# A change to a kernel

A Trainium2 kernel in Tile. Each change is traced through the code before it is run; then its result is given, and at the end why.

## The inputs

From the reference program:

~~~python
kernel_name = 'mk_conv_seq_d2_conv_nchw1024_94f0dd'
~~~

The reference program's inputs, by name, type and shape:

~~~text
x: float32 [4, 1024, 32, 32]
L0_conv_w_qkv: float32 [3072, 1024]
L0_conv_b_qkv: float32 [3072]
L0_conv_q_norm_w: float32 [1024]
L0_conv_k_norm_w: float32 [1024]
L0_conv_w_proj: float32 [1024, 1024]
L0_conv_norm_out_w: float32 [1024]
L1_conv_w1: float32 [256, 1024, 1, 1]
L1_conv_b1: float32 [256]
L1_conv_g1: float32 [256]
L1_conv_be1: float32 [256]
L1_conv_w2: float32 [256, 256, 3, 3]
L1_conv_b2: float32 [256]
L1_conv_g2: float32 [256]
L1_conv_be2: float32 [256]
L1_conv_w3: float32 [1024, 256, 1, 1]
L1_conv_b3: float32 [1024]
L1_conv_g3: float32 [1024]
L1_conv_be3: float32 [1024]
L1_conv_residual_scale: float32 [1]
~~~

## The kernel

This version passes the check below. Parts that the changes do not touch are left out, as marked.

~~~python
from collections import deque
from contextlib import ExitStack
import numpy as np
import concourse.bass as bass
import concourse.tile as tile
from concourse import mybir
from concourse.masks import make_identity
from concourse._compat import with_exitstack
F32 = mybir.dt.float32
AF = mybir.ActivationFunctionType
ALU = mybir.AluOpType
AX = mybir.AxisListType
PSUM = bass.MemoryType.PSUM
DRAM = bass.MemoryType.DRAM
P = 128
B, C, H, W = 4, 1024, 32, 32
N = H * W
NT = C // P
HD = 64
NHP = C // (2 * HD)
CH = 512
NCH = N // CH
FB = P
NFB = C // FB
PL = 256
NPT = PL // P
EPS_RMS = 1e-6
EPS_BN = 1e-5
WQ, WK, WV, WP, W1 = 0, NFB, 2 * NFB, 3 * NFB, 4 * NFB
_COLS = [
# ... lines 31 to 34 left out
COL = {}
# ... lines 36 to 39 left out
NVEC = _at
SWAP = [i ^ 1 for i in range(32)]
NH = NT // 2
NG = NT // 2
QH = P // 4
SUMS = ("S2", "S1", "S3", "S4")
OUTER = ("A11", "A12", "S2", "S3", "S1", "S4", "A22")
TARGET = ("22", "11", "12", "21", "22", "12", "21")
QT = CH // 2
DEN_MIN, DEN_MAX = 1e-9, 1e15
@with_exitstack
def layers_kernel(ctx, tc, x, wblk, w2, w3, vecs, cos, sin, out):
    nc = tc.nc
    flag = ctx.enter_context(tc.tile_pool(name="flag", bufs=1))
    bad = flag.tile([1, 1], mybir.dt.int32, name="bad")
    program(tc, x, wblk, w2, w3, vecs, cos, sin, out, bad)
    shifted = nc.values_load(bad[0:1, 0:1], min_val=0, max_val=P)
    with tc.If(shifted > 0):
        program(tc, x, wblk, w2, w3, vecs, cos, sin, out, None)
@with_exitstack
def program(ctx, tc, x, wblk, w2, w3, vecs, cos, sin, out, bad):
# ... lines 61 to 63 left out
    const = ctx.enter_context(tc.tile_pool(name=f"const{u}", bufs=1))
    dram = ctx.enter_context(tc.tile_pool(name=f"dram{u}", bufs=1, space=DRAM))
    x1d = dram.tile([NT, P, B * N], F32, name=f"x1d{u}")
    h1d = dram.tile([NPT, P, B * N], F32, name=f"h1d{u}")
    ones = const.tile([P, P], F32, name="ones")
    nc.vector.memset(ones, 1.0)
    halves = const.tile([P, QH], F32, name="halves")
# ... lines 71 to 73 left out
    eps_rms = const.tile([P, 1], F32, name="eps_rms")
    nc.vector.memset(eps_rms, EPS_RMS)
    eps_q = const.tile([P, 1], F32, name="eps_q")
    nc.vector.memset(eps_q, HD * EPS_RMS)
    eps_bn = const.tile([P, 1], F32, name="eps_bn")
    nc.vector.memset(eps_bn, EPS_BN)
    vec = const.tile([P, NVEC], F32, name="vec")
    nc.gpsimd.dma_start(vec, vecs)
    def col(name, i=0):
        return vec[:, COL[name] + i : COL[name] + i + 1]
    wqk = const.tile([P, NT], F32, name="wqk")
# ... lines 85 to 87 left out
    wqk_other = const.tile([P, NT], F32, name="wqk_other")
    nc.vector.stream_shuffle(wqk_other, wqk, SWAP)
    alpha = const.tile([P, 1], F32, name="alpha")
    sp = [const.tile([P, 1], F32, name=f"sp{i}") for i in range(5)]
# ... lines 92 to 105 left out
    h2stats = const.tile([P, NPT, B * NCH, nc.vector.BN_STATS_DIM], F32, name="h2stats")
    h1stats = const.tile([P, NPT, B * NCH, nc.vector.BN_STATS_DIM], F32, name="h1stats")
    wd = dram.tile([4 * NG, len(SUMS), P, NH * P], F32, name=f"wd{u}")
    wd2 = dram.tile([4, len(OUTER), len(SUMS), P, CH], F32, name=f"wd2{u}")
    dens = dram.tile([P, CH], F32, name=f"dens{u}")
    inv_d = dram.tile([3 * B, N], F32, name=f"inv_d{u}")
    norms_done = list(range(3 * B))
    with tc.tile_pool(name=f"st{u}", bufs=2) as st, ExitStack() as s:
        tp = s.enter_context(tc.tile_pool(name=f"tp{u}", bufs=1))
        kp = s.enter_context(tc.tile_pool(name=f"kp{u}", bufs=1))
        wring = s.enter_context(tc.tile_pool(name=f"wring{u}", bufs=8))
        tmp = s.enter_context(tc.tile_pool(name=f"tmp{u}", bufs=4))
        big = s.enter_context(tc.tile_pool(name=f"big{u}", bufs=3))
        acc = s.enter_context(tc.tile_pool(name=f"acc{u}", bufs=2))
        inner = s.enter_context(ExitStack())
        kv = inner.enter_context(tc.tile_pool(name=f"kv{u}", bufs=1))
        xp = inner.enter_context(tc.tile_pool(name=f"xp{u}", bufs=1))
        cosT = tp.tile([P, N], F32, tag="cos", name="cosT")
        sinT = tp.tile([P, N], F32, tag="sin", name="sinT")
        def load_tables(queue):
            for i in range(2):
                queue.dma_start(sinT[i::2, :], sin[1 - i :: 2, :])
            queue.dma_start(cosT, cos)
        ident = None
        if bad is None:
            ident = kv.tile([P, P], F32, name="ident")
# ... lines 132 to 136 left out
        def psum_for(stage):
            open_pools.close()
            psum.clear()
            sizes = {
                "proj": [("o1", [P, CH], 4), ("o2", [P, CH], 4)],
                "att": [("sc", [P, 2, CH], 3), ("cx", [P, 2, CH], 1)],
            }[stage]
            for name, shape, bufs in sizes:
                pool = open_pools.enter_context(
                    tc.tile_pool(name=f"{name}{u}{nc.next_id()}", bufs=bufs, space=PSUM, reuse_waits="tile")
                )
                psum[name] = (pool, shape)
        def bank(kind, name):
            pool, shape = psum[kind]
            return pool.tile(shape, F32, tag=kind, name=name)
        def temp(name):
            return tmp.tile([P, CH], F32, tag="tmp", name=name)
        def big_temp(name):
            return big.tile([P, N], F32, tag="big", name=name)
        def load_x(b, c, rows=range(NT), queue=nc.sync):
            for i in rows:
                queue.dma_start(xs[b][:, i, half[c]], x[b, i * P : (i + 1) * P, half[c]])
        def chunk(name):
            return wring.tile([P, NH, P], F32, tag="w", name=name)
        def flat(t):
            return t.rearrange("p a b -> p (a b)")
        def block(base, f, ih, name):
            t = chunk(f"w_{name}")
            nc.sync.dma_start(flat(t), wblk[base + f][:, ih * NH * P : (ih + 1) * NH * P])
            return t
# ... lines 167 to 179 left out
        TT = 0.21
        later, waiting = [], deque()
        pace = {"at": 0, "room": 0.0, "hold": False, "tables": 0.0}
        def spend(cost):
            pace["room"] -= cost
        def after(n, step):
            later.append((pace["at"] + n, step))
        def product_done(share=1.0):
            pace["at"] += share
            pace["room"] = min(pace["room"] + share, 1.2)
            due = [s for at, s in sorted(later, key=lambda e: e[0]) if at <= pace["at"]]
            later[:] = [(at, s) for at, s in later if at > pace["at"]]
            for step in due:
                step()
            while waiting and pace["room"] > 0 and not pace["hold"]:
                next_waiting()
        def next_waiting():
            cost, step = waiting.popleft()
            spend(cost)
            step()
        def rest(leave=0):
            while later or len(waiting) > leave:
                product_done()
        def sums(ts, bs, i):
            at, low = slice(i, i + 2), slice(i + NH, i + NH + 2)
            b11, b12, b21, b22 = (bs[:, r, h] for r in (at, low) for h in half)
            t1, t2, t4 = (t[:, at, :] for t in ts)
            nc.vector.tensor_tensor(t1, b12, b11, ALU.subtract)
            nc.vector.tensor_tensor(t2, b22, t1, ALU.subtract)
            nc.vector.tensor_tensor(b12, b22, b12, ALU.subtract)
            nc.vector.tensor_tensor(t4, b21, t2, ALU.subtract)
        def queue_sums(ts, bs):
            for i in range(0, NH, 2):
                waiting.append((7 * TT, lambda i=i: sums(ts, bs, i)))
        def project(b, base, bs, ts, outs, bias, squares, tag, w1=None):
            right = {
# ... lines 216 to 220 left out
            def product(o, w, name, first, last):
                r = right[name]
                for i in range(NH):
                    nc.tensor.matmul(
                        o, w[:, i, :], r(i), start=first and i == 0, stop=last and i == NH - 1,
                        skip_group_check=True,
                    )
            def take(out, o, c):
                if c is None:
                    nc.scalar.copy(out, o)
                else:
                    nc.scalar.activation(out, o, AF.Identity, bias=col(bias, c))
            def add(out, o, c):
                spend(TT)
                nc.vector.scalar_tensor_tensor(out, o, col(bias, c), out, ALU.add, ALU.add)
            def add_sbuf(out, t):
                spend(TT)
                nc.vector.tensor_tensor(out, t, out, ALU.add)
# ... lines 239 to 282 left out
        def quarters(of, ob, tb, oq, tq, tokens=False):
            if tokens:
                return of[:, 4 * tb + 2 * tq : 4 * tb + 2 * tq + 2, ob * CH + oq * QT : ob * CH + (oq + 1) * QT]
            return of[:, 4 * ob + 2 * oq : 4 * ob + 2 * oq + 2, tb * CH + tq * QT : tb * CH + (tq + 1) * QT]
        def quarter(t, base, k, oq, iq, queue=nc.sync):
            ob, ih = {"A11": (0, 0), "A12": (0, 1), "A22": (1, 1)}.get(OUTER[k], (None, None))
            if ob is None:
                at = base // NT * NG + 2 * oq
                src = wd[at : at + 2, SUMS.index(OUTER[k]), :, iq * QT : (iq + 1) * QT]
            else:
                at = base + ob * NG + 2 * oq
                src = wblk[at : at + 2][:, :, ih * CH + iq * QT : ih * CH + (iq + 1) * QT]
            queue.dma_start(t.rearrange("p (g f) -> p g f", g=2), src.rearrange("g p f -> p g f"))
        def prepare(which, base, k, alloc, queue):
            a11, a12, a21, a22 = a = alloc(f"pre_{which}_{k}")
            for i, t in enumerate(a):
                quarter(t, base, k, i // 2, i % 2, queue)
            def make():
                nc.vector.tensor_tensor(a22, a21, a22, ALU.add)
                nc.vector.tensor_tensor(a21, a11, a21, ALU.subtract)
                nc.vector.tensor_tensor(a11, a22, a11, ALU.subtract)
                nc.vector.tensor_tensor(a12, a12, a11, ALU.subtract)
                for m, t in enumerate((a11, a22, a21, a12)):
                    nc.gpsimd.dma_start(wd2[which, k, m], t)
            return make
# ... lines 308 to 312 left out
            def make():
                nc.vector.tensor_tensor(a22, a21, a22, ALU.add)
                nc.vector.tensor_tensor(a21, a11, a21, ALU.subtract)
                nc.vector.tensor_tensor(a11, a22, a11, ALU.subtract)
                nc.vector.tensor_tensor(a12, a12, a11, ALU.subtract)
                for o, t in enumerate((a11, a22, a21, a12)):
                    nc.gpsimd.dma_start(wd[base // NT * NG + g, o], t)
            return make
        def stay(tile, g):
            return lambda name: [tile[:, 2 * o + g // 2, half[g % 2]] for o in (0, 3, 2, 1)]
# ... lines 323 to 328 left out
            def make():
                nc.vector.tensor_tensor(a22, a21, a22, ALU.add)
                nc.vector.tensor_tensor(a21, a11, a21, ALU.subtract)
                nc.vector.tensor_tensor(a11, a22, a11, ALU.subtract)
                nc.vector.tensor_tensor(a12, a12, a11, ALU.subtract)
                for m, t in enumerate((a11, a22, a21, a12)):
                    nc.gpsimd.dma_start(wd2[which, k, m].rearrange("p (g f) -> p g f", g=2), t)
            return make
        def pieces(name):
            return [flat(chunk(f"w_{name}_{i}")) for i in range(4)]
        def big_pieces(name):
            return [t[:, h] for t in (big_temp(f"{name}_{i}") for i in range(2)) for h in half]
        def inner_sums(right, room, k, part):
            t1, t2, t3, t4 = room(k)
            spend(2 * TT)
            if part == 0:
                nc.vector.tensor_tensor(t1, right(k, 0, 1), right(k, 0, 0), ALU.subtract)
                nc.vector.tensor_tensor(t2, right(k, 1, 1), t1, ALU.subtract)
            else:
                nc.vector.tensor_tensor(t3, right(k, 1, 1), right(k, 0, 1), ALU.subtract)
                nc.vector.tensor_tensor(t4, right(k, 1, 0), t2, ALU.subtract)
        ahead = []
        def project2(b, which, base, right, room, spare, first, dest, tokens, tag, ready):
            n, H2 = f"{tag}_{b}", 0.5
            w, banks_, t_ = {}, {}, {}
            def weights(k):
                w[k] = [chunk(f"w_{n}_{k}_{m}") for m in range(7)]
                for m, t in enumerate(w[k]):
                    if m in (0, 1, 6):
                        quarter(flat(t), base, k, m // 6, m and 1)
                    else:
                        nc.sync.dma_start(flat(t), wd2[which, k, m - 2])
            def mm(o, wt, r, first, last):
                wt = flat(wt).rearrange("p (g i f) -> p g i f", g=2, i=2)
                for q in range(2):
                    for i in range(2):
                        at = dict(start=first and q == 0 and i == 0, stop=last and q == 1 and i == 1)
                        if tokens:
                            nc.tensor.matmul(
                                o[:, q].rearrange("p (g f) -> p g f", g=2), r[:, i, q * P : (q + 1) * P],
                                wt[:, :, i, :], skip_group_check=True, **at,
                            )
                        else:
                            nc.tensor.matmul(o[:, q], wt[:, q, i, :], r[:, i, :], skip_group_check=True, **at)
            def b_(k, iq, tq):
                return right(k, iq, tq)
            def inner(k, part):
                t_[k] = room(k)
                inner_sums(right, room, k, part)
            def bank2(kind, name):
                return bank(kind, name).rearrange("p (q e) -> p q e", q=2)
            def target(k, oq, tq):
                ob, tb = (int(i) - 1 for i in TARGET[k])
                return quarters(dest, ob, tb, oq, tq, tokens)
            def part(k, oq, tq):
                return spare(k, oq, tq) if k > 4 else target(k, oq, tq)
            def add(out, a, b):
                spend(TT)
                nc.vector.tensor_tensor(out, a, b, ALU.add)
            def part_done(k, oq, tq):
                if k > 4:
                    add(target(k, oq, tq), target(k, oq, tq), part(k, oq, tq))
            def add_to(k, oq, tq, o):
                add(part(k, oq, tq), part(k, oq, tq), o)
                part_done(k, oq, tq)
            def whole(c, h):
                ob, tb = (int(i) - 1 for i in c)
                if tokens:
                    return dest[:, 4 * tb + 2 * h : 4 * tb + 2 * h + 2, ob * CH : (ob + 1) * CH]
                return dest[:, 4 * ob + 2 * h : 4 * ob + 2 * h + 2, half[tb]]
            def block_sum(c, other):
                for h in range(2):
                    spend(2 * TT)
                    nc.vector.tensor_tensor(whole(c, h), whole(c, h), whole(other, h), ALU.add)
            def outer_done(k):
                pairs = {1: ["11 22"], 2: ["12 22"], 3: ["21 12"], 4: ["12 22", "22 21"]}
                for pair in pairs.get(k, []):
                    block_sum(*pair.split())
                finished = {1: "11", 4: "22", 5: "12", 6: "21"}
                if k in finished:
                    ready(finished[k])
            def start(k):
                weights(k)
                o = banks_[k] = [bank2("o1", f"p1_{n}_{k}"), None, None]
                mm(o[0], w[k][0], b_(k, 0, 0), True, False)
                nc.scalar.copy(part(k, 0, 0), o[0])
                product_done(H2)
            def second(k):
                o = banks_[k][1] = bank2("o2", f"p2_{n}_{k}")
                mm(o, w[k][1], b_(k, 1, 0), True, True)
                after(2 * H2, lambda: add_to(k, 0, 0, o))
                product_done(H2)
# ... lines 421 to 426 left out
            for k in range(len(OUTER)):
                more = k + 1 < len(OUTER)
                pace["hold"] = tokens and not more
                o = banks_[k][0]
                mm(o, w[k][2], t_[k][1], False, False)
# ... lines 432 to 466 left out
        def qk_proj(b, base, bs, ts, bias, dst, tag, w1=None, two=None, bias_later=False):
            total = acc.tile([P, N], F32, tag="tot", name=f"sq{tag}_{b}")
            seen = set()
            def outs(g):
                return [dst[:, f, h] for f in (g, g + NG) for h in half]
            def squares(at, c, bias=None):
                bias = 0.0 if bias is None else bias
                if c not in seen:
                    seen.add(c)
                    nc.scalar.activation(total[:, half[c]], at, AF.Square, bias=bias)
                    return
                sq = temp(f"sq_{tag}_{b}")
                nc.scalar.activation(sq, at, AF.Square, bias=bias)
                def more():
                    spend(TT)
                    nc.vector.tensor_tensor(total[:, half[c]], total[:, half[c]], sq, ALU.add)
                after(0.5, more)
# ... lines 484 to 486 left out
            def ready(c):
                ob, tb = (int(i) - 1 for i in c)
                for i in range(NG):
                    f = ob * NG + i
                    def done(f=f):
                        at = dst[:, f, half[tb]]
                        if bias and not bias_later:
                            nc.scalar.activation(at, at, AF.Identity, bias=col(bias, f))
                        squares(at, tb, col(bias, f) if bias and bias_later else None)
                    after(0.5 * (i + 1), done)
            project2(b, two[0], base, *two[1:], dst, False, tag, ready)
            return total
        def operand(bs, ts):
            def right(k, iq, tq):
                name = OUTER[k]
                at = slice(2 * iq, 2 * iq + 2), slice(tq * QT, (tq + 1) * QT)
                if name in ("S2", "S1", "A22"):
                    return ts[{"S1": 0, "S2": 1, "A22": 2}[name]][:, at[0], at[1]]
                rb, tb = {"A11": (0, 0), "A12": (1, 0), "S3": (0, 1), "S4": (1, 1)}[name]
                return quarters(bs, rb, tb, iq, tq)
            return right
        def in_place(bs, ts, dest, tokens):
            right = operand(bs, ts)
            def room(k):
                e = [
                    quarters(dest, 1, 0, i, j, tokens) if k < 2 else right(0, i, j)
                    for i in range(2) for j in range(2)
                ]
                if k < 2:
                    e[3 - k] = quarters(dest, 0, 1, 1, 1 - k, tokens)
                    return e[0], e[1], e[2], e[3]
                return e[0], e[1], right(k, 0, 1), e[2 + k % 2]
            def spare(k, oq, tq):
                return right(1, k % 2, 1) if (oq, tq) == (0, 1) else right(1, oq, 0)
            return right, room, spare
        def beside(bs, ts, units, odd):
            def room(k):
                at = 8 + 4 * ((k + odd) % 2)
                return units[at : at + 4]
            def spare(k, oq, tq):
                return units[2 * (k % 2)] if (oq, tq) == (0, 1) else units[4 + 2 * oq]
            return operand(bs, ts), room, spare
        def inverse_rms(total, eps, scale, name, then):
            r = temp(f"rms_{name}")[:, :QT]
            row = inv_d[norms_done.pop(0)]
            def root():
                o = bank("o2" if name in ("q_0", "k_0") else "o1", f"ss_{name}")[:, :QT]
                for q in range(4):
                    nc.tensor.matmul(
                        o[q * QH : (q + 1) * QH, :], ones[:, :QH], total[:, q * QT : (q + 1) * QT],
                        start=True, stop=True,
                    )
                nc.scalar.activation(r, o, AF.Sqrt, bias=eps, scale=scale)
                after(0.5, invert)
            def invert():
                spend(3 * TT)
                nc.vector.reciprocal(r, r)
                nc.gpsimd.dma_start(row.rearrange("(q t) -> q t", q=4), r[::QH, :])
                nc.gpsimd.dma_start(total, row.partition_broadcast(P))
                after(2.5, then)
            after(4, root)
        def rope(b, dst, total, eps, scale, w, tag, biased=True):
            def tables():
                for t in (sinT, cosT):
                    nc.vector.tensor_tensor(t, t, total, ALU.mult)
            def turn(f):
                k, other = dst[:, f, :], big_temp(f"{tag}s_{b}_{f}")
                for i, (t, table) in enumerate(((other, sinT), (k, cosT))):
                    if w is not None:
                        nc.vector.scalar_tensor_tensor(t, k, w[i][:, f : f + 1], table, ALU.mult, ALU.mult)
                    elif biased:
                        nc.vector.tensor_tensor(t, k, table, ALU.mult)
                    else:
                        nc.vector.scalar_tensor_tensor(t, k, col("bq", f), table, ALU.add, ALU.mult)
                for i in range(2):
                    nc.gpsimd.dma_start(dst[i::2, f, :], other[1 - i :: 2, :], accum_op=ALU.add)
                if f == NT - 1 and (b, tag) != (B - 1, "k"):
                    load_tables(nc.gpsimd)
                    pace["tables"] = pace["at"] + 3.7
            def then():
                if pace["at"] < pace["tables"]:
                    after(pace["tables"] - pace["at"], then)
                    return
                waiting.append((4 * TT, tables))
                for f in range(NT):
                    waiting.append((4 * TT, lambda f=f: turn(f)))
            inverse_rms(total, eps, scale, f"{tag}_{b}", then)
        def shifts(q_all, k_all, n, hp, c):
            rows = []
            for j in range(2):
                d = slice(j * HD, (j + 1) * HD)
                row = temp(f"row_{n}_{j}")[0:1, :]
                for t in range(CH // P):
                    sc = bank("sc", f"sm_{n}_{j}_{t}")
                    q = q_all[d, hp, c * CH + t * P : c * CH + (t + 1) * P]
                    for kh in range(N // CH):
                        nc.tensor.matmul(sc[:, kh], q, k_all[d, hp, half[kh]], start=True, stop=True)
                    m = acc.tile([P, 1], F32, tag="m", name=f"m_{n}_{j}_{t}")
                    nc.vector.tensor_reduce(m, sc.rearrange("p a k -> p (a k)"), AX.X, ALU.max, negate=True)
                    o = bank("sc", f"mt_{n}_{j}_{t}")[:, 0]
                    nc.tensor.matmul(o[0:1, :P], m, ident, start=True, stop=True)
                    nc.vector.tensor_copy(row[:, t * P : (t + 1) * P], o[0:1, :P])
                rows.append(row)
            return rows
        def mean_of_v(q_all, c, hp, w, engine=nc.gpsimd):
            cx = q_all[:, hp, half[c]]
            nc.vector.tensor_tensor(cx, cx, w, ALU.mult)
            engine.tensor_scalar(cx, cx, col("bv", hp), None, ALU.add)
        def attention(b, c, q_all, k_all, v, probs_, late, ready, extra, slow, steps_in_all, load_parts, fold, then, own):
            at = half[c]
            sums_, contexts = [], []
            for hp in range(NHP):
                n = f"{b}_{c}_{hp}"
                rows = shifts(q_all, k_all, n, hp, c) if bad is None else None
                probs = []
                for t in range(N // P):
                    p = probs_[:, t]
                    sc = bank("sc", f"sc_{n}_{t}")
                    for keys in (low, high):
                        for j, d in enumerate((low, high)):
                            nc.tensor.matmul(
                                sc[keys, j], k_all[d, hp, t * P + keys.start : t * P + keys.stop], q_all[d, hp, at],
                                start=True, stop=bad is not None,
                            )
                    if bad is None:
                        for j in range(2):
                            nc.tensor.matmul(sc[:, j], ones[0:1, :], rows[j], start=False, stop=True)
                    nc.scalar.activation(p, sc, AF.Exp)
                    if t == (3 if b == 0 else 1) and late:
                        late.pop(0)()
                    if t in (5, 6) and biases:
                        biases.pop(0)()
                    if b == 0 and t == 2 and half_done and half_done[0][0] <= c * NHP + hp:
                        half_done.pop(0)[1]()
                    if t == 1:
                        if b == 0:
                            d_ = own[hp % 4 // 2][:, hp % 2 * 2 : hp % 2 * 2 + 2, :]
                        elif fold and hp % 2 == 0:
                            d_ = fold[hp // 4][:, hp % 4 // 2 * 2 : hp % 4 // 2 * 2 + 2, :]
                        else:
                            d_ = acc.tile([P, 2, CH], F32, tag="tot", name=f"den_{n}")
                    if t == 3:
                        load_parts()
                    if t == 1:
                        nc.vector.tensor_tensor(d_, probs[0], p, ALU.add)
                    elif t > 1:
                        nc.vector.tensor_tensor(d_, d_, p, ALU.add)
                    probs.append(p)
                if (c, hp) == (NCH - 1, NHP - 1):
                    then()
                o = bank("cx", f"cx_{n}")
                for t in range(N // P):
                    for j in range(2):
                        h0 = (2 * hp + j) * HD
                        for i, keys in enumerate((low, high)):
                            nc.tensor.matmul(
                                o[j * HD : (j + 1) * HD, i], v[keys, t, h0 : h0 + HD], probs[t][keys, j],
                                start=(t == 0), stop=(t == N // P - 1),
                            )
                cx = q_all[:, hp, at]
                nc.scalar.copy(cx, o[:, 0])
                if b == 0 and (c, hp) != (NCH - 1, NHP - 1):
                    other = temp(f"cx_{n}")
                    nc.scalar.copy(other, o[:, 1])
                    nc.gpsimd.dma_start(cx, other, accum_op=ALU.add)
                else:
                    contexts.append((cx, o[:, 1]))
                sums_.append(d_)
                if hp % 2 == min(b, 1) or (c, hp) == (NCH - 1, NHP - 1):
                    for r in ready:
                        if b > 0:
                            mean_of_v(q_all, *r)
                        elif (c, hp) == (NCH - 1, NHP - 1):
                            mean_of_v(q_all, *r, nc.vector)
                        else:
                            mean_and_bias(q_all, *r)
                    ready.clear()
                if fold:
                    halve(hp, d_, fold[hp // 4][:, hp % 4 // 2 * 2 : hp % 4 // 2 * 2 + 2, :])
                    if hp % 4 == 3:
                        eights.append((hp + 2, lambda n=n, hp=hp: sum_of_eight(b, n, hp, fold[hp // 4], ready)))
                if half_done and half_done[0][0] <= c * NHP + hp:
                    half_done.pop(0)[1]()
                if slow:
                    slow.pop(0)()
                if waiting:
                    next_waiting()
                slots = NCH * NHP - 1
                if extra and steps_in_all == 0 and hp > 0:
                    extra.pop(0)()
                for _ in range(len(extra) - -(-steps_in_all * max(slots - 1 - c * NHP - hp, 0) // slots) if steps_in_all else 0):
                    extra.pop(0)()
                if contexts:
                    nc.vector.tensor_tensor(contexts[0][0], *contexts.pop(0), ALU.add)
                if eights and eights[0][0] <= c * NHP + hp:
                    eights.pop(0)[1]()
                if hp % 2 == 0 or fold:
                    continue
                if (c, hp) == (NCH - 1, NHP - 1):
                    def last(ds=sums_):
                        last_inverses(b, c, hp, n, sums_of_four(n, ds), ready)
                    if b == 0:
                        after(0.5, last)
                    else:
                        last()
                else:
                    late.append(lambda n=n, hp=hp, ds=sums_: inverses(b, c, hp, n, sums_of_four(n, ds), ready))
                sums_ = []
        def sums_of_four(n, sums_):
            if n == f"0_{NCH - 1}_{NHP - 1}":
                dn = bank("o2", f"dn_{n}")
            else:
                dn = bank("sc", f"dn_{n}")[:, 0]
            for i, d_ in enumerate(sums_):
                for j in range(2):
                    q = slice((2 * i + j) * QH, (2 * i + j + 1) * QH)
                    nc.tensor.matmul(dn[q, :], ones[:, :QH], d_[:, j], start=True, stop=True)
            return dn
        half_done, eights, biases = [], [], []
        def mean_and_bias(q_all, c, hp, w):
            cx = q_all[:, hp, half[c]]
            nc.vector.tensor_tensor(cx, cx, w, ALU.mult)
            biases.append(lambda: nc.scalar.activation(cx, cx, AF.Identity, bias=col("bv", hp)))
        low, high = slice(0, P // 2), slice(P // 2, P)
        def halve(hp, d_, home):
            if hp % 2 == 0:
                nc.gpsimd.dma_start(home[low], home[high], accum_op=ALU.add)
            else:
                nc.gpsimd.dma_start(home[high], d_[high])
                nc.gpsimd.dma_start(home[high], d_[low], accum_op=ALU.add)
        def sum_of_eight(b, n, hp, home, ready):
            dn = bank("sc", f"dn_{n}")[:, 0]
            for i in range(4):
                nc.tensor.matmul(dn[i * QH : (i + 1) * QH, :], halves, home[:, i, :], start=True, stop=True)
            r = temp(f"rec_{n}")
            nc.scalar.copy(r, dn)
            k = 2 * b * NCH * NHP + 2 * (hp - 3)
            few, rows = to_few(n, k, 8, r[:: QH // 2, :])
            def invert():
                nc.vector.reciprocal(few, few)
                nc.sync.dma_start(rows, few)
                for i in range(2):
                    at = k + 4 * i
                    spread(0, hp - 2 + 2 * i, n + f"_{i}", ready, [dens[at : at + 2, :], dens[at + 2 : at + 4, :]])
            half_done.append((hp + 3, invert))
        def to_few(n, k, rows_, r):
            nc.sync.dma_start(dens[k : k + rows_, :], r)
            per = rows_ * CH // P
            few = st.tile([P, 8 * CH // P], F32, tag="few", name=f"few_{n}")[:, :per]
            rows = dens[k : k + rows_, :].rearrange("r (a t) -> (r a) t", t=per)
            nc.sync.dma_start(few, rows)
            return few, rows
        def inverses(b, c, hp, n, dn, ready):
            r = temp(f"rec_{n}")
            k = 2 * ((b * NCH + c) * NHP + hp - 1)
            nc.scalar.copy(r, dn)
            few, rows = to_few(n, k, 4, r[::QH, :])
            def invert():
                nc.vector.reciprocal(few, few)
                nc.sync.dma_start(rows, few)
                spread(c, hp, n, ready, [dens[k + j : k + j + 3 : 2, :] for j in range(2)])
            half_done.append((c * NHP + hp + 2 if b == 0 and (c, hp) != (NCH - 1, NHP - 3) else 0, invert))
        def last_inverses(b, c, hp, n, dn, ready):
            k = 2 * ((b * NCH + c) * NHP + hp - 1)
            r = temp(f"rec_{n}")
            nc.scalar.copy(r, dn)
            nc.vector.reciprocal(r, r)
            nc.gpsimd.dma_start(dens[k : k + 4, :], r[::QH, :])
            spread(c, hp, n, ready, [dens[k + j : k + j + 3 : 2, :] for j in range(2)], nc.gpsimd)
        def spread(c, hp, n, ready, rows, queue=nc.sync):
            w = big_temp(f"inv_{n}")
            for j in range(2):
                queue.dma_start(
                    w[j * HD : (j + 1) * HD, :].rearrange("p (i t) -> p i t", i=2), rows[j].partition_broadcast(HD)
                )
            for i in range(2):
                ready.append((c, hp - 1 + i, w[:, half[i]]))
        def o_norm(b, total, ys):
            def norm(f):
                y = ys[:, f, :]
                nc.vector.scalar_tensor_tensor(y, y, col("ow", f), total, ALU.mult, ALU.mult)
                nc.gpsimd.dma_start(x1d[f, :, b * N : (b + 1) * N], y)
            def then():
                waiting.extend([(2 * TT, lambda f=f: norm(f)) for f in range(NT)])
            inverse_rms(total, eps_rms, 1.0 / C, f"y_{b}", then)
        def last_norm(b, total, ys):
            def norm(f):
                y = ys[:, f, :]
                nc.vector.scalar_tensor_tensor(y, y, col("ow", f), total, ALU.mult, ALU.mult)
                nc.gpsimd.dma_start(y, x[b, f * P : (f + 1) * P, :], accum_op=ALU.add)
                if f == NT - 1:
                    for i in range(NT):
                        nc.gpsimd.dma_start(x1d[i, :, b * N : (b + 1) * N], ys[:, i, :])
            def then():
                waiting.extend([(2 * TT, lambda f=f: norm(f)) for f in range(NT)])
            inverse_rms(total, eps_rms, 1.0 / C, f"y_{b}", then)
        def conv1_weights(name):
            return [[block(W1, f, ih, f"c1_{name}_{f}_{ih}") for ih in range(2)] for f in range(NPT)]
        def conv1(b, f, c, w, ys, then=None):
            o = bank("o2", f"c1_{b}_{c}_{f}")
            for i in range(NT):
                ih, ii = divmod(i, NH)
                nc.tensor.matmul(
                    o, w[f][ih][:, ii, :], ys[:, i, half[c]], start=(i == 0), stop=(i == NT - 1)
                )
                if i == NH - 1:
                    product_done()
            h = temp(f"h1_{b}_{c}_{f}")
            nc.scalar.activation(h, o, AF.Identity, bias=col("b1", f))
            def done():
                keep_h1(b, f, c, h)
                if then is not None:
                    then()
            after(1, done)
            product_done()
        def keep_h1(b, f, c, h):
            nc.vector.bn_stats(h1stats[:, f, b * NCH + c, :], h)
            nc.sync.dma_start(h1d[f, :, b * N + c * CH : b * N + (c + 1) * CH], h)
        def conv1_sums(w):
            (a11, a12), (a21, a22) = w
            s2, s1, s3, s4 = (chunk(f"c1_{o}") for o in SUMS)
            nc.vector.tensor_tensor(s1, a21, a22, ALU.add)
            nc.vector.tensor_tensor(s2, s1, a11, ALU.subtract)
            nc.vector.tensor_tensor(s3, a11, a21, ALU.subtract)
            nc.vector.tensor_tensor(s4, a12, s2, ALU.subtract)
            return s2, s1, s3, s4
        def t_sums(ys, t1, t2, i, steps=range(4)):
            at, low = slice(i, i + 2), slice(i + NH, i + NH + 2)
            b11, b12, b21, b22 = (ys[:, r, h] for r in (at, low) for h in half)
            for out, p, q in [(t1, b12, b11), (t2, b22, t1), (b12, b22, b12), (b21, b21, t2)][steps[0] : steps[-1] + 1]:
                nc.vector.tensor_tensor(out, p, q, ALU.subtract)
        mine = {}
        def four(o, wt, rows, first, last):
            for i in range(NH):
                nc.tensor.matmul(
                    o, wt[:, i, :], rows(i), start=first and i == 0, stop=last and i == NH - 1,
                    skip_group_check=True,
                )
# ... lines 825 to 832 left out
            def done():
                nc.vector.scalar_tensor_tensor(h, o2, col("b1", 0), h, ALU.add, ALU.add)
                keep_h1(b, 0, 0, h)
# ... lines 836 to 853 left out
            def done22():
                nc.vector.tensor_tensor(h22, h22, p5, ALU.add)
                keep_h1(b, 1, 1, h22)
# ... lines 857 to 860 left out
            def done12():
                nc.vector.scalar_tensor_tensor(h12, o2, col("b1", 0), h12, ALU.add, ALU.add)
                keep_h1(b, 0, 1, h12)
# ... lines 864 to 871 left out
        def norm_of(stats, g, be, name):
            mv = st.tile([P, nc.vector.BN_AGGR_DIM], F32, tag="mv", name=f"mv_{name}")
            nc.vector.bn_aggr(mv, stats.rearrange("p a s -> p (a s)"))
            sc = st.tile([P, 1], F32, tag=f"sc{name[0]}", name=f"sc_{name}")
            nc.scalar.activation(sc, mv[:, 1:2], AF.Sqrt, bias=eps_bn)
            nc.vector.reciprocal(sc, sc)
            nc.vector.tensor_tensor(sc, sc, g, ALU.mult)
            sh = st.tile([P, 1], F32, tag=f"sh{name[0]}", name=f"sh_{name}")
            nc.vector.tensor_tensor(sh, mv[:, 0:1], sc, ALU.mult)
            nc.vector.tensor_tensor(sh, be, sh, ALU.subtract)
            return sc, sh
        uw = {}
        def filters():
# ... lines 885 to 887 left out
            def load():
                for dy in range(3):
                    for dx, slot in enumerate((0, 1, 3)):
                        nc.gpsimd.dma_start(
                            raw[dy][:, slot, :].rearrange("p (c f) -> p c f", c=NPT), taps[:, :, 3 * dy + dx, :]
                        )
            steps.append(load)
            two = [tp.tile([P, 2, CH], F32, tag=n, name=f"u2_{n}") for n in ("cos", "sin")]
            def sums_of(g0, g1, g2, new):
                nc.vector.tensor_tensor(new, g0, g2, ALU.add)
                nc.scalar.mul(g1, g1, 0.5)
                nc.vector.scalar_tensor_tensor(g1, new, 0.5, g1, ALU.mult, ALU.add)
                nc.vector.tensor_tensor(new, new, g1, ALU.subtract)
            for dy in range(3):
                r = raw[dy]
                steps.append(lambda r=r: sums_of(r[:, 0], r[:, 1], r[:, 3], r[:, 2]))
            for h in range(2):
                js = slice(2 * h, 2 * h + 2)
                steps.append(lambda h=h, js=js: sums_of(*(raw[dy][:, js] for dy in range(3)), two[h]))
            for i in range(4):
                for j in range(4):
                    uw[i, j] = two[j // 2][:, j % 2] if i == 2 else raw[(0, 1, None, 2)[i]][:, j]
            return steps
        def read_back(b, rows=range(NT), queue=nc.sync):
            for i in rows:
                queue.dma_start(back[b][:, i, :], x1d[i, :, b * N : (b + 1) * N])
        def x_tile(b):
            return xp.tile([P, NT, N], F32, tag="x", name=f"x_{b}")
        def t_tiles(b):
            return [tp.tile([P, NH, CH], F32, tag=f"T{i}", name=f"t{i}_{b}") for i in range(3)]
        def v_room(name):
            return kv.tile([P, N // P, C], F32, tag="v", name=name)
        def units_of(room):
            units = [flat(room[:, i // 2 : i // 2 + 1, :])[:, half[i % 2]] for i in range(16)]
            return [t.rearrange("p (q e) -> p q e", q=2) for t in units]
        def weight_parts(parts, first, step, lag, alloc):
            for i, part in enumerate(parts):
                after(first + i * step, lambda part=part: after(lag, part(alloc, nc.gpsimd)))
        def pieces_of(tile, cols=NCH):
            at = deque(tile[:, i, h] for i in range(tile.shape[1]) for h in half[:cols])
            def alloc(name):
                at.rotate(-4)
                return [at[i] for i in range(-4, 0)]
            return alloc
# ... lines 932 to 938 left out
        def blocks_of(base):
            return [lambda alloc, queue, g=g: prepare_blocks(base, g, alloc, queue) for g in range(NG)]
# ... lines 941 to 963 left out
        for b in range(B):
            units = units_of(room)
            q_all = kv.tile([P, NT, N], F32, tag="q", name=f"q_{b}")
            two2 = None
            if b > 0:
                two2 = [beside(xs[b], ts[b], units, odd) for odd in (1, 0)]
                two2.append(in_place(xs[b], ts[b], room, True))
                ahead.append(two2[1][:2])
            two = (0, *two2[0], False) if b > 0 else None
            if b == 0:
                unused = kp.tile([P, NT, N], F32, tag="k", name="unused")
# ... lines 975 to 982 left out
            k_all = kp.tile([P, NT, N], F32, tag="k", name=f"k_{b}")
            if b > 0:
                ahead.append(two2[2][:2])
            two = (3, *two2[1], False) if b > 0 else None
            if b == 0:
# ... lines 988 to 1004 left out
            def load_parts():
                while todo and len(made) < 2:
                    made.append(todo.pop(0)(pieces, nc.sync))
            extra = [lambda: made.pop(0)()] * len(todo)
            load_parts()
            late, ready, steps_in_all = [], [], len(extra)
            def add_residual(f, b=b - 1):
                nc.gpsimd.dma_start(
                    x1d[f, :, b * N : (b + 1) * N], x[b, f * P : (f + 1) * P, :], accum_op=ALU.add
                )
            slow = [lambda: None] * 3 + [lambda f=f: add_residual(f) for f in range(NT)] if b > 0 else []
            probs_ = xp.tile([P, N // P, 2, CH], F32, tag="x", name=f"p_{b}")
            fold = [None, None]
            own = None
            if b == 0:
                own = [tp.tile([P, NH, CH], F32, tag=t, name=f"den_{b}_{t}") for t in ("T0", "T2")]
            if b > 0:
                fold[0] = [tp.tile([P, NH, CH], F32, tag=t, name=f"den_{b}_{t}") for t in ("T0", "T2")]
            tc_, two = [], []
            def then(b=b, q_all=q_all, tc_=tc_, two=two):
                yt[b] = kp.tile([P, NT, N], F32, tag="k", name=f"y_{b}")
                two += [2, *in_place(q_all, tc_, yt[b], False), False]
                for part in range(2):
                    inner_sums(two[1], two[2], 0, part)
            for c in range(NCH):
                if (b, c) == (B - 1, NCH - 1):
                    extra = filters()
                attention(
                    b, c, q_all, k_all, v, probs_, late, ready, extra, slow, steps_in_all, load_parts, fold[c], then, own
                )
            psum_for("proj")
# ... lines 1036 to 1039 left out
            def means(q_all=q_all, ready=ready):
                for r in ready:
                    mean_of_v(q_all, *r, nc.vector)
# ... lines 1043 to 1045 left out
            if b + 1 < B:
# ... lines 1047 to 1055 left out
                for i in range(0, NH, 2):
                    def queue(b=b, i=i):
                        waiting.append((7 * TT, lambda: sums(ts[b + 1], xs[b + 1], i)))
                    after(3 + 1.5 * (2 * i + 3) + 2, queue)
            else:
# ... lines 1061 to 1065 left out
                def first_sums(i):
                    t2[i] = big_temp(f"t2_1_{i}").rearrange("p (a t) -> p a t", a=2)
                    t_sums(back[1], t1[:, i : i + 2, :], t2[i], i, range(3))
                for i in range(0, NH, 2):
                    after(15 + 3 * i, lambda i=i: waiting.append((5 * TT, lambda: first_sums(i))))
            if b + 1 < B:
                ahead.append(beside(xs[b + 1], ts[b + 1], units_of(room), 1)[:2])
            ty = qk_proj(b, WP, q_all, tc_, None, yt[b], "y", None, two)
            if b + 1 < B:
# ... lines 1075 to 1078 left out
        back[2] = kv.tile([P, NT, N], F32, tag="q", name="back")
# ... lines 1080 to 1104 left out
        if bad is not None:
            dt = temp("dens")
            nc.sync.dma_start(dt, dens)
            lim = [const.tile([P, 1], F32, name=f"lim{i}") for i in range(2)]
# ... lines 1109 to 1114 left out
        vp = s.enter_context(tc.tile_pool(name=f"vp{u}", bufs=1, reuse_waits="tile"))
        hx = s.enter_context(tc.tile_pool(name=f"hx{u}", bufs=3, reuse_waits="tile"))
        pad = [vp.tile([P, H + 2, W + 2], F32, name=f"pad{i}") for i in range(NPT)]
        cols = vp.tile([P, 4, H + 2, W // 2], F32, name="cols")
        for i in range(NPT):
            nc.gpsimd.memset(pad[i], 0.0)
        TR, TC = H // 2, W // 2
        n1, n2, vt, h1, h2 = {}, {}, {}, {}, {}
        def load_h1(b):
            for i in range(NPT):
                h1[b, i] = hx.tile([P, N], F32, tag="hx", name=f"h1l_{b}_{i}")
                nc.sync.dma_start(h1[b, i], h1d[i, :, b * N : (b + 1) * N])
        def fill(b, i):
            nc.scalar.activation(
                pad[i][:, 1 : H + 1, 1 : W + 1], h1[b, i].rearrange("p (a c) -> p a c", a=H), AF.Relu,
                bias=n1[i][1], scale=n1[i][0],
            )
        def differences(out, d, k):
            d0, d1, d2, d3 = d
            p, q, op = (
                (d0, d2, ALU.subtract), (d1, d2, ALU.add), (d2, d1, ALU.subtract), (d1, d3, ALU.subtract)
            )[k]
            nc.vector.tensor_tensor(out, p, q, op)
        def across(i, j):
            d = pad[i].rearrange("p r (c q) -> p q r c", q=2)
            differences(cols[:, j], (d[:, 0, :, :TC], d[:, 1, :, :TC], d[:, 0, :, 1:], d[:, 1, :, 1:]), j)
        def down(b, i, row, j=None):
            if (b, i) not in vt:
                vt[b, i] = vp.tile([P, 4, 4, TR * TC], F32, tag=f"V{b % 2}{i}", name=f"V_{b}_{i}")
            if j is None or isinstance(j, slice):
                js = slice(0, 4) if j is None else j
                d = cols[:, js].rearrange("p j (r q) c -> p q j r c", q=2)
# ... lines 1147 to 1153 left out
        def transform(b, i):
            return [lambda j=j: across(i, j) for j in range(4)] + [lambda r=r: down(b, i, r) for r in range(4)]
        def norm1(f):
            n1[f] = norm_of(h1stats[:, f], col("g1", f), col("be1", f), f"1_{f}")
        def first_channels():
            norm1(0)
            fill(0, 0)
            for js in (slice(1, 3), slice(0, 4, 3)):
                for j in range(4)[js]:
                    across(0, j)
                for row in range(4):
                    down(0, 0, row, js)
            fill(1, 0)
        def other_channels():
            norm1(1)
            fill(0, 1)
            for j in (1, 2, 0, 3):
                across(1, j)
                for r in range(2):
                    down(0, 1, r, j)
            for r in range(2, 4):
                down(0, 1, r)
# ... lines 1176 to 1183 left out
        ps = s.enter_context(tc.tile_pool(name=f"ps2{u}", bufs=8, space=PSUM, reuse_waits="tile"))
        banks, nq = {}, {}
        def uv(b, f, h, which, i):
            for o, j in zip(banks[b, f, h], (1, 2) if which == 0 else (0, 3)):
                for r in range(2):
                    nc.tensor.matmul(
                        o[:, r * TR * TC : (r + 1) * TR * TC],
                        uw[2 * h + r, j][:, i * PL + f * P : i * PL + (f + 1) * P], vt[b, i][:, 2 * h + r, j],
                        start=which == 0 and i == 0 and r == 0, stop=which == 1 and i == NPT - 1 and r == 1,
                        skip_group_check=True,
                    )
        def start_banks(b, f, h):
            banks[b, f, h] = [ps.tile([P, CH], F32, tag="mm", name=f"c2{q}_{b}_{f}_{h}") for q in "xy"]
        def copies(b, f, h):
            out = []
            for q, o in zip("xy", banks[b, f, h]):
                t = temp(f"c2{q}_{b}_{f}_{h}")
                nc.scalar.copy(t, o)
                out.append(t)
            banks[b, f, h] += out
        def outputs(b, f, h):
            ox, oy, m1, m2 = banks[b, f, h]
            n = nq[h] = acc.tile([P, 2, CH], F32, tag="tot", name=f"n_{b}_{f}_{h}")
# ... lines 1207 to 1228 left out
        h2_all = kp.tile([P, NT, N], F32, tag="k", name="h2")
# ... lines 1230 to 1232 left out
        def x1_home(f):
            if f % 4 not in homes:
                if f % 4 < 2:
                    t = vp.tile([P, B, N], F32, tag=f"V0{f % 4}", name=f"x1_{f}")
                    homes[f % 4] = [t[:, b] for b in range(B)]
                else:
                    homes[f % 4] = []
                    for tag in (("T0", "T1"), ("T2", "cos", "sin"))[f % 4 - 2]:
                        t = tp.tile([P, 2 if tag[0] == "T" else 1, N], F32, tag=tag, name=f"x1_{f}_{tag}")
                        homes[f % 4] += [t[:, i] for i in range(t.shape[1])]
            return homes[f % 4]
        def load_x1(f):
            for b in range(B):
                x1[f, b] = x1_home(f)[b]
                nc.sync.dma_start(x1[f, b], x1d[f, :, b * N : (b + 1) * N])
        due = None
        for b in range(B):
# ... lines 1250 to 1283 left out
            if b == 0 and bad is not None:
                o = ps.tile([P, CH], F32, tag="mm", name="fit")
# ... lines 1286 to 1291 left out
        h3s = [vp.tile([P, B, N], F32, tag=f"V1{i}", name=f"h3_{i}") for i in range(2)]
        def residual(f, b, sc, at):
            h = h3s[f % 2][:, b, at]
            nc.vector.scalar_tensor_tensor(h, h, sc, x1[f, b][:, at], ALU.mult, ALU.add)
        def finish(f, b, sh, at):
            h = h3s[f % 2][:, b, at]
            nc.scalar.activation(h, h, AF.Relu, bias=sh)
            nc.sync.dma_start(out[b, f * P : (f + 1) * P, at], h)
        norms = {}
        whole = slice(0, N)
        for f in range(NT):
            if f > 0 and f + 2 < NT:
                load_x1(f + 2)
            stats = st.tile([P, B * NCH, nc.vector.BN_STATS_DIM], F32, tag="s3", name=f"s3_{f}")
            os = [ps.tile([P, CH], F32, tag="mm", name=f"c3_{f}_{i}") for i in range(B * NCH)]
# ... lines 1307 to 1309 left out
            for i, k in order:
# ... lines 1311 to 1319 left out
                nc.vector.bn_stats(stats[:, i, :], h)
                if f > 0 and 1 <= i < 1 + B:
                    residual(f - 1, i - 1, norms[f - 1][0], whole)
                if f > 0 and 2 <= i < 2 + B:
                    finish(f - 1, i - 2, norms[f - 1][1], whole)
            sc, sh = norms[f] = norm_of(stats, col("g3", f), col("be3", f), f"3_{f}")
# ... lines 1326 to 1351 left out
def _blocks(w):
    o, i = w.shape
    return w.reshape(o // FB, FB, i // P, P).transpose(0, 3, 2, 1).reshape(o // FB, P, -1)
def kernel(**inputs):
# ... lines 1356 to 1360 left out
    def cols(v):
        return v.reshape(-1, P).T
# ... lines 1363 to 1383 left out
    for name, v in given.items():
        v = np.ascontiguousarray(v)
        arrays[f"in_{name}_dram"] = v
        args.append(nc.dram_tensor(f"in_{name}_dram", v.shape, mybir.dt.from_np(v.dtype), kind="ExternalInput").ap())
    args.append(nc.dram_tensor("out_0_dram", (B, C, N), F32, kind="ExternalOutput").ap())
# ... lines 1389 to 1393 left out
~~~

## The check

Each version is built for the chip and then run in the instruction-level simulator with its race detector on. The run must end, and the outputs must be finite and agree with the reference within bounds. A version can fail by a data race, a semaphore race, a deadlock, NaN or inf, wrong values, a read of memory that it has not written, or a refusal by the build. The simulator fills memory that was never written with NaN and refuses most reads of bytes that still belong to an earlier tile. Tile gives a tile its slot at its first write; tiles of one tag take their slots in the order in which the code first writes them, while other ready work may be reordered; a deadlock over slots is found when the kernel is built. The race detector takes semaphore waits and drains, with what follows from them, as order. Queue order serves between TensorE's matmuls and transposes, except in the row-tile case below; on another engine it does not order a compute instruction's write after an earlier compute instruction's read, whatever the distance. It also counts as data races, when nothing orders them, two engines on one PSUM bank and 32-partition quadrant, reads included; two matmuls from different row tiles of one tiling mode into one bank and quadrant; and two Pool instructions in which different Q7 cores both read or both write the same 16 partitions, the cores being counted from each operand's start partition. A wait on an engine's compute instruction covers its earlier compute instructions. Most reads of SBUF or PSUM bytes last written under another tensor's name are refused, padding included.

## Change 1, to the kernel above

~~~diff
--- before.py
+++ after.py
@@ -612,11 +612,11 @@
                         for j in range(2):
                             nc.tensor.matmul(sc[:, j], ones[0:1, :], rows[j], start=False, stop=True)
                     nc.scalar.activation(p, sc, AF.Exp)
-                    if t == (3 if b == 0 else 1) and late:
+                    if t == (3 if b == 0 and (c, hp) != (NCH - 1, NHP - 2) else 1) and late:
                         late.pop(0)()
                     if t in (5, 6) and biases:
                         biases.pop(0)()
-                    if b == 0 and t == 2 and half_done and half_done[0][0] <= c * NHP + hp:
+                    if b == 0 and t == 2 and half_done and half_done[0][0] < c * NHP + hp:
                         half_done.pop(0)[1]()
                     if t == 1:
                         if b == 0:
@@ -745,7 +745,7 @@
                 nc.vector.reciprocal(few, few)
                 nc.sync.dma_start(rows, few)
                 spread(c, hp, n, ready, [dens[k + j : k + j + 3 : 2, :] for j in range(2)])
-            half_done.append((c * NHP + hp + 2 if b == 0 and (c, hp) != (NCH - 1, NHP - 3) else 0, invert))
+            half_done.append((c * NHP + hp + (1.5 if hp < NHP - 3 or c < NCH - 1 else 1) if b == 0 else 0, invert))
         def last_inverses(b, c, hp, n, dn, ready):
             k = 2 * ((b * NCH + c) * NHP + hp - 1)
             r = temp(f"rec_{n}")
~~~

### Trace

1. Hunk by hunk.
 - Hunk 1a: the `late` pop for b == 0 becomes `3 if b == 0 and (c, hp) != (NCH - 1, NHP - 2) else 1`. It touches an "sc" PSUM tile, one "tmp" tile, one "few" tile, rows of `dens`, and the PE, ACT and sync queues.
 - Hunk 1b: the t == 2 test on `half_done` goes from `<=` to `<`.
 - Hunk 2: the threshold appended by `inverses` becomes slot + 1.5 or slot + 1 for b == 0, and 0 otherwise.

2. Constants: NHP = 1024/128 = 8 and NCH = 2, so slot s = c*8 + hp runs 0..15. For b == 0, `fold` is `[None, None]`, so every odd hp queues `late.append(...)`, except slot 15, which goes to `last_inverses`. `inverses` is therefore queued at slots 1, 3, 5, 7, 9, 11 and 13.

3. Do the new thresholds move an `invert`?
 - Slot 1: the late step runs at slot 2, t = 3. The old threshold was 3, the new one is 2.5. At the end of slot 2, 2.5 <= 2 is false. At slot 3, t = 2, 2.5 < 3 is true. The old code also fired there, by 3 <= 3.
 - Slot 7 (c = 0, hp = 7): `c < NCH - 1` gives 8.5. The late step runs at slot 8, t = 3; 8.5 <= 8 fails; slot 9, t = 2 fires. The old 9 <= 9 gave the same place.
 - Slot 11 (c = 1, hp = 3): 12.5 fires at slot 13, t = 2, as 13 did.

4. Slot 13 (c = 1, hp = 5): neither `hp < 5` nor `c < 1` holds, so the threshold is 14. The late step now runs at slot 14, t = 1, before the t == 2 test. Would `invert` then fire at t = 2 of the same slot, while the `few` DMAs are young? The test is now 14 < 14, which is false. At the end of slot 14, `half_done[0][0] <= c * NHP + hp` is 14 <= 14, so it fires there. The old threshold 0 also fired there. Slot 14's `ready` loop stands before that call, so the `spread` entries wait for slot 15 as before.

5. For b > 0 the pop stays at t == 1 and the threshold is 0. The `<` line is guarded by `b == 0`, and `sum_of_eight` appends only when `fold` is set. Nothing moves there. `late` holds one entry at slot 14, since slot 12 popped slot 11's.

6. What remains is one motion: the denominators of hp 4 and 5 (c = 1) are summed after t = 1 of slot 14 instead of after t = 3. Does the new hp = 6 accumulator overwrite what these matmuls read? `own[hp % 4 // 2]` gives own[0][:, 0:2] and own[0][:, 2:4] for hp 4 and 5. For hp 6 it gives own[1][:, 0:2], a different tile (T2 rather than T0). The last writes of hp 5, `tensor_tensor(d_, d_, p, ALU.add)` at t = 7, are written in slot 13, so the operands are complete in program order. Tile places the DVE-to-PE wait.

7. PSUM: "sc" has three slots of two banks. The order becomes sc_0, sc_1, dn, sc_2 and onwards. `dn` waits for the tile three earlier, whose `Exp` is already written; sc_2 and the following tiles wait for `nc.scalar.copy(r, dn)` in turn. Is there a cycle? ACT's copy waits on PE's dn matmuls, these wait on slot 13's DVE adds, and these wait on slot 13's `Exp`s, all earlier. None waits on slot 14's later work.

8. Could dn's matmuls collide with a score matmul from another row tile? They use all 128 rows and write four 32-partition quadrants of bank 0. An earlier or later score tile in that slot is separated by an ACT read that has waited on PE. The Trainium skill asks for a guard by bank and quadrant, and the read between the tiles gives it.

9. Tag "tmp" (four slots): in slot 14 the order is the two `row_` tiles (second program only), then `rec_`, then `cx_`. No temp is taken between t = 1 and t = 3, so the sequence is unchanged. In the second program `rec_` takes the place of slot 13's second row, whose readers are written before. "few" keeps its order too.

10. Sync queue: `to_few` writes `dens[k : k + 4]` with k = 2*(8 + 5 - 1) = 24, rows used by this pair alone, then reads them back through the same DRAM tile, whose dependency is tracked. `load_parts()` at t == 3 stood after the late step in the old order and still does.

11. Operands and shapes are those of the existing calls. The thresholds are compared only with ints and never used as an index. The lines left out (`project2`, `qk_proj` and the rest) are not moved.

12. The riskiest new access is the dn matmul group at slot 14, t = 1. It is closed by `d_ = own[hp % 4 // 2]...`, which puts hp 6 in the other tile, and by the copy that frees the "sc" slot. No fault was found. The forecast is that the version passes, the change being a small retiming of one denominator step.

Verdict before the run: it passes the check (chance of passing: 95 in 100).

### Result

The version passed the check. It also gave the right result on a Trainium2 chip.

## Why change 1 passed

A near version deadlocked:

~~~text
DeadlockException: Deadlock detected!
Tile q_1_3928 (needed by I-3949, InstTensorCopy from kernel.py::414) is waiting for a slot of tag 'q' of pool 'kvf' (bufs=1); all of that tag's slots are held by q_0_199.
Tile w_q_1_1_3_3983 (needed by I-3990, InstDMACopy from kernel.py::360) is waiting for a slot of tag 'w' of pool 'wringf' (bufs=8); all of that tag's slots are held by w_q_1_0_2_3932, w_q_1_0_3_3933, w_q_1_0_4_3934, w_q_1_0_5_3935, w_q_1_0_6_3936, w_q_1_1_0_3980, w_q_1_1_1_3981, w_q_1_1_2_3982.
If the tiles on a line above must be live at the same time, raise bufs= for their tag or give some of them another tag.
  line 1389, in kernel: with tile.TileContext(nc) as tc:
~~~

From that version to this one:

~~~diff
--- before.py
+++ after.py
@@ -617,5 +617,5 @@
                     if t in (5, 6) and biases:
                         biases.pop(0)()
-                    if b == 0 and t == 2 and half_done and half_done[0][0] <= c * NHP + hp:
+                    if b == 0 and t == 2 and half_done and half_done[0][0] < c * NHP + hp:
                         half_done.pop(0)[1]()
                     if t == 1:
@@ -746,5 +746,5 @@
                 nc.sync.dma_start(rows, few)
                 spread(c, hp, n, ready, [dens[k + j : k + j + 3 : 2, :] for j in range(2)])
-            half_done.append((c * NHP + hp + 2 if b == 0 and (c, hp) != (NCH - 1, NHP - 3) else 0, invert))
+            half_done.append((c * NHP + hp + (1.5 if hp < NHP - 3 or c < NCH - 1 else 1) if b == 0 else 0, invert))
         def last_inverses(b, c, hp, n, dn, ready):
             k = 2 * ((b * NCH + c) * NHP + hp - 1)
~~~

The delicate place is slot 14 (b = 0, c = 1, hp = 6). Its ready loop runs `mean_and_bias`, which appends one ACT step per entry to `biases`; `if t in (5, 6) and biases:` pops two per slot. Slot 14's loop already holds hp 2 and 3, whose `invert` ran at slot 13, t = 2. Those two steps exactly use up slot 15's two pops.

With the early `late` pop, `inverses` for hp 4 and 5 runs at t = 1. In the near version its threshold is 0, and `half_done[0][0] <= c * NHP + hp` holds at t = 2, so `spread` fills `ready` before slot 14's loop. Four steps are queued and two stay over. The printed pop is not guarded by `b`, so they would be written in b = 1's attention, using `q_0` after `q_1` has been asked for. Tag `q` has one slot: the message shows `q_1_3928` waiting while `q_0_199` holds it. The `w` line is likely the stall behind it.

Here the threshold is 14 and the test `<`: 14 < 14 fails, and 14 <= 14 fires after the loop. Slot 15 then uses `mean_of_v(q_all, *r, nc.vector)`, which leaves nothing in `biases`. Both edits are needed: 14 <= 14 and 0 < 14 would each fire at t = 2 (not run).

The trace in hindsight. One clause of step 7 is off: by its own rule of three slots, `sc_2` and `sc_3` wait for the `Exp`s of `sc_0` and `sc_1`, and `sc_4` is the first to wait for dn's copy; its finding of no cycle stands. Step 4 decided it: 14 < 14 is false, the `invert` fires at the end of slot 14, and "the `spread` entries wait for slot 15 as before". Its question was about young `few` DMAs, though; the danger was four entries in `biases` against two pops, which no step counted. Step 12 therefore named the dn matmuls as the riskiest access, where the near version's message points to tag `q`. The pass, and the right result on the chip, settle the doubts of steps 6 to 10 for this version. That no unseen line pops `biases` between the two attentions remains an inference, supported by the message.

To carry over. When a deferred step that feeds a queue drained a fixed number of times per slot is moved earlier, count entries against pops up to the end of the batch. An entry left over may use a bufs=1 tile after its successor has been asked for.
